# Buffer hand-back between engines in the mean-aggregation phase of a four-layer GNN kernel

A Trainium2 kernel in raw Bass, reviewed for correctness before it was run.

## The reference

~~~python
import numpy as np
import jax
import jax.numpy as jnp
def _softmax(x, axis=-1):
    return jax.nn.softmax(x, axis=axis)
def _gelu(x):
    return jax.nn.gelu(x, approximate=True)
def _silu(x):
    return jax.nn.silu(x)
def _sigmoid(x):
    return jax.nn.sigmoid(x)
def _layernorm(x, axis=-1, eps=1e-05):
    m = jnp.mean(x, axis=axis, keepdims=True)
    v = jnp.var(x, axis=axis, keepdims=True)
    return (x - m) / jnp.sqrt(v + eps)
def _scatter_add(tgt, idx, src, axis=0):
    return tgt.at[idx].add(src)
def _segment_sum(src, seg, n):
    return jax.ops.segment_sum(src, seg, n)
kernel_name = 'mk_gnn_resnorm_d4_gnn_r8_0006fc'
def setup_inputs(seed: int=0):
    np.random.seed(seed)
    _w = jnp.asarray
    def _rec_inputs():
        import jax
        import jax.numpy as jnp
        _gk = jax.random.key(seed)
        x = -0.0003713 + 1 * jax.random.normal(jax.random.fold_in(_gk, 1), (6250, 128), jnp.float32)
        _s = jax.random.randint(jax.random.fold_in(_gk, 2), (50000,), 0, 6250, jnp.int32)
        _d = jax.random.randint(jax.random.fold_in(_gk, 3), (50000,), 0, 6250, jnp.int32)
        _loop = jnp.arange(6250, dtype=jnp.int32)
        src = jnp.concatenate([_s, _d, _loop])
        dst = jnp.concatenate([_d, _s, _loop])
        _o = jnp.argsort(dst, stable=True)
        src = src[_o]
        dst = dst[_o]
        edge_weight = jax.random.uniform(jax.random.fold_in(_gk, 13), (106250,), jnp.float32, 0.0, 1)
        return (x, src, dst, edge_weight)
    x, src, dst, edge_weight = _rec_inputs()
    def _L0_gnn_setup():
        import jax, jax.numpy as jnp
        import numpy as np
        N = 12500
        E = 100000
        D = 128
        key = jax.random.key(seed)
        ks = jax.random.split(key, 12)
        s = lambda fan_in: 1.0 / np.sqrt(fan_in)
        return {'h': jax.random.normal(ks[0], (N, D), dtype=jnp.float32), 'w': jax.random.uniform(ks[1], (E,), dtype=jnp.float32), 'src': jax.random.randint(ks[2], (E,), 0, N, dtype=jnp.int32), 'dst': jax.random.randint(ks[3], (E,), 0, N, dtype=jnp.int32), 'W1': jax.random.uniform(ks[4], (2 * D + 1, D), jnp.float32, -s(2 * D + 1), s(2 * D + 1)), 'b1': jnp.zeros((D,), jnp.float32), 'W2': jax.random.uniform(ks[5], (D, D), jnp.float32, -s(D), s(D)), 'b2': jnp.zeros((D,), jnp.float32), 'U1': jax.random.uniform(ks[6], (2 * D, D), jnp.float32, -s(2 * D), s(2 * D)), 'c1': jnp.zeros((D,), jnp.float32), 'U2': jax.random.uniform(ks[7], (D, D), jnp.float32, -s(D), s(D)), 'c2': jnp.zeros((D,), jnp.float32)}
    _L0_gnn_all = _L0_gnn_setup()
    _L0_gnn_in = {k: v for k, v in _L0_gnn_all.items() if k in ('W1', 'b1', 'W2', 'b2', 'U1', 'c1', 'U2', 'c2')}
    del _L0_gnn_all
    def _L1_gnn_setup():
        import jax, jax.numpy as jnp
        import numpy as np
        N_VAR, N_FAC, N_EDGE, D = (12500, 6250, 125000, 128)
        key = jax.random.key(seed)
        ks = jax.random.split(key, 8)
        return {'variables': jax.random.normal(ks[0], (N_VAR, D), dtype=jnp.float32), 'factors': jax.random.normal(ks[1], (N_FAC, D), dtype=jnp.float32), 'senders': jax.random.randint(ks[2], (N_EDGE,), 0, N_VAR), 'receivers': jax.random.randint(ks[3], (N_EDGE,), 0, N_FAC), 'Wm': jax.random.normal(ks[4], (2 * D, D), dtype=jnp.float32) * (1.0 / np.sqrt(2 * D)), 'bm': jnp.zeros((D,), dtype=jnp.float32), 'Wc': jax.random.normal(ks[5], (2 * D, D), dtype=jnp.float32) * (1.0 / np.sqrt(2 * D)), 'bc': jnp.zeros((D,), dtype=jnp.float32)}
    _L1_gnn_all = _L1_gnn_setup()
    _L1_gnn_in = {k: v for k, v in _L1_gnn_all.items() if k in ('factors', 'Wm', 'bm', 'Wc', 'bc')}
    del _L1_gnn_all
    def _L2_gnn_setup():
        import jax, jax.numpy as jnp
        import numpy as np
        N = 6250
        E = 100000
        F_IN = 128
        HEADS = 4
        OUT_PER_HEAD = 32
        NEG_SLOPE = 0.2
        def _leaky_relu(v, slope):
            return jnp.where(v >= 0, v, slope * v)
        key = jax.random.key(seed)
        k1, k2, k3, k4, k5 = jax.random.split(key, 5)
        x = jax.random.normal(k1, (N, F_IN), dtype=jnp.float32)
        edge_index = jax.random.randint(k2, (2, E), 0, N, dtype=jnp.int64)
        limW = float(np.sqrt(6.0 / (F_IN + OUT_PER_HEAD)))
        W = jax.random.uniform(k3, (HEADS, F_IN, OUT_PER_HEAD), jnp.float32, -limW, limW)
        lima = float(np.sqrt(6.0 / (OUT_PER_HEAD + 1)))
        a_l = jax.random.uniform(k4, (HEADS, OUT_PER_HEAD), jnp.float32, -lima, lima)
        a_r = jax.random.uniform(k5, (HEADS, OUT_PER_HEAD), jnp.float32, -lima, lima)
        return {'x': x, 'edge_index': edge_index, 'W': W, 'a_l': a_l, 'a_r': a_r}
    _L2_gnn_all = _L2_gnn_setup()
    _L2_gnn_in = {k: v for k, v in _L2_gnn_all.items() if k in ('W', 'a_l', 'a_r')}
    del _L2_gnn_all
    def _L3_gnn_setup():
        import jax, jax.numpy as jnp
        import numpy as np
        N_NODES = 12500
        N_EDGES = 200000
        IN_FEAT = 128
        HID_FEAT = 128
        OUT_FEAT = 128
        def _mean_aggregate(h, src, dst, num_nodes):
            msgs = h[src]
            summed = jax.ops.segment_sum(msgs, dst, num_segments=num_nodes)
            deg = jax.ops.segment_sum(jnp.ones((src.shape[0],), h.dtype), dst, num_segments=num_nodes)
            deg = jnp.maximum(deg, 1.0)
            return summed / deg[:, None]
        key = jax.random.key(seed)
        k1, k2, k3, k4, k5 = jax.random.split(key, 5)
        x = jax.random.normal(k1, (N_NODES, IN_FEAT), dtype=jnp.float32)
        W_in = jax.random.normal(k2, (2, IN_FEAT, HID_FEAT), dtype=jnp.float32) * (1.0 / np.sqrt(IN_FEAT))
        W_out = jax.random.normal(k3, (2, HID_FEAT, OUT_FEAT), dtype=jnp.float32) * (1.0 / np.sqrt(HID_FEAT))
        src = jax.random.randint(k4, (N_EDGES,), 0, N_NODES, dtype=jnp.int32)
        dst = jax.random.randint(k5, (N_EDGES,), 0, N_NODES, dtype=jnp.int32)
        return {'x': x, 'W_in': W_in, 'W_out': W_out, 'src': src, 'dst': dst}
    _L3_gnn_all = _L3_gnn_setup()
    _L3_gnn_in = {k: v for k, v in _L3_gnn_all.items() if k in ('W_in', 'W_out')}
    del _L3_gnn_all
    return {'x': x, 'src': src, 'dst': dst, 'edge_weight': edge_weight, 'L0_gnn_W1': _L0_gnn_in['W1'], 'L0_gnn_b1': _L0_gnn_in['b1'], 'L0_gnn_W2': _L0_gnn_in['W2'], 'L0_gnn_b2': _L0_gnn_in['b2'], 'L0_gnn_U1': _L0_gnn_in['U1'], 'L0_gnn_c1': _L0_gnn_in['c1'], 'L0_gnn_U2': _L0_gnn_in['U2'], 'L0_gnn_c2': _L0_gnn_in['c2'], 'L1_gnn_factors': _L1_gnn_in['factors'], 'L1_gnn_Wm': _L1_gnn_in['Wm'], 'L1_gnn_bm': _L1_gnn_in['bm'], 'L1_gnn_Wc': _L1_gnn_in['Wc'], 'L1_gnn_bc': _L1_gnn_in['bc'], 'L2_gnn_W': _L2_gnn_in['W'], 'L2_gnn_a_l': _L2_gnn_in['a_l'], 'L2_gnn_a_r': _L2_gnn_in['a_r'], 'L3_gnn_W_in': _L3_gnn_in['W_in'], 'L3_gnn_W_out': _L3_gnn_in['W_out']}
def reference(x, src, dst, edge_weight, L0_gnn_W1, L0_gnn_b1, L0_gnn_W2, L0_gnn_b2, L0_gnn_U1, L0_gnn_c1, L0_gnn_U2, L0_gnn_c2, L1_gnn_factors, L1_gnn_Wm, L1_gnn_bm, L1_gnn_Wc, L1_gnn_bc, L2_gnn_W, L2_gnn_a_l, L2_gnn_a_r, L3_gnn_W_in, L3_gnn_W_out):
    import jax
    import jax.numpy as jnp
    def _L0_gnn_ref(h, w, src, dst, W1, b1, W2, b2, U1, c1, U2, c2):
        import jax, jax.numpy as jnp
        import numpy as np
        N = 12500
        E = 100000
        D = 128
        n = h.shape[0]
        msg_in = jnp.concatenate([h[src], h[dst], w[:, None]], axis=1)
        msg = jax.nn.relu(msg_in @ W1 + b1) @ W2 + b2
        agg = jax.ops.segment_max(msg, dst, num_segments=n)
        deg = jax.ops.segment_sum(jnp.ones((dst.shape[0],), jnp.int32), dst, num_segments=n)
        agg = jnp.where((deg > 0)[:, None], agg, jnp.zeros((), h.dtype))
        upd_in = jnp.concatenate([h, agg], axis=1)
        return jax.nn.relu(upd_in @ U1 + c1) @ U2 + c2
    def _L1_gnn_ref(variables, factors, senders, receivers, Wm, bm, Wc, bc):
        import jax, jax.numpy as jnp
        import numpy as np
        N_VAR, N_FAC, N_EDGE, D = (12500, 6250, 125000, 128)
        x_i = variables[senders]
        x_j = factors[receivers]
        x = jnp.concatenate([x_i, x_j], axis=-1)
        msg = jax.nn.relu(x @ Wm + bm)
        agg = jax.ops.segment_sum(msg, senders, num_segments=variables.shape[0])
        h = jnp.concatenate([variables, agg], axis=-1)
        h = jax.nn.relu(h @ Wc + bc)
        return variables + h
    def _L2_gnn_ref(x, edge_index, W, a_l, a_r):
        import jax, jax.numpy as jnp
        import numpy as np
        N = 6250
        E = 100000
        F_IN = 128
        HEADS = 4
        OUT_PER_HEAD = 32
        NEG_SLOPE = 0.2
        def _leaky_relu(v, slope):
            return jnp.where(v >= 0, v, slope * v)
        src, dst = (edge_index[0], edge_index[1])
        n = x.shape[0]
        Wh = jnp.einsum('nf,kfh->knh', x, W)
        e_l = jnp.einsum('knh,kh->kn', Wh, a_l)
        e_r = jnp.einsum('knh,kh->kn', Wh, a_r)
        e = _leaky_relu(e_l[:, src] + e_r[:, dst], NEG_SLOPE)
        seg_max = jax.vmap(lambda ee: jax.ops.segment_max(ee, dst, num_segments=n))(e)
        seg_max = jnp.maximum(seg_max, -1000000000.0)
        exp_e = jnp.exp(e - seg_max[:, dst])
        denom = jax.vmap(lambda ee: jax.ops.segment_sum(ee, dst, num_segments=n))(exp_e)
        alpha = exp_e / (denom[:, dst] + 1e-16)
        weighted = alpha[..., None] * Wh[:, src, :]
        out = jax.vmap(lambda w: jax.ops.segment_sum(w, dst, num_segments=n))(weighted)
        return out.transpose(1, 0, 2).reshape(n, -1)
    def _L3_gnn_ref(x, W_in, W_out, src, dst):
        import jax, jax.numpy as jnp
        import numpy as np
        N_NODES = 12500
        N_EDGES = 200000
        IN_FEAT = 128
        HID_FEAT = 128
        OUT_FEAT = 128
        def _mean_aggregate(h, src, dst, num_nodes):
            msgs = h[src]
            summed = jax.ops.segment_sum(msgs, dst, num_segments=num_nodes)
            deg = jax.ops.segment_sum(jnp.ones((src.shape[0],), h.dtype), dst, num_segments=num_nodes)
            deg = jnp.maximum(deg, 1.0)
            return summed / deg[:, None]
        n = x.shape[0]
        neigh = _mean_aggregate(x, src, dst, n)
        h = x @ W_in[0] + neigh @ W_in[1]
        h = jax.nn.relu(h)
        neigh = _mean_aggregate(h, src, dst, n)
        h = h @ W_out[0] + neigh @ W_out[1]
        return h
    edge_index = jnp.stack([src, dst])
    x = _layernorm(x + _L0_gnn_ref(x, edge_weight, src, dst, L0_gnn_W1, L0_gnn_b1, L0_gnn_W2, L0_gnn_b2, L0_gnn_U1, L0_gnn_c1, L0_gnn_U2, L0_gnn_c2), axis=-1)
    x = _layernorm(x + _L1_gnn_ref(x, L1_gnn_factors, src, dst, L1_gnn_Wm, L1_gnn_bm, L1_gnn_Wc, L1_gnn_bc), axis=-1)
    x = _layernorm(x + _L2_gnn_ref(x, edge_index, L2_gnn_W, L2_gnn_a_l, L2_gnn_a_r), axis=-1)
    x = _layernorm(x + _L3_gnn_ref(x, L3_gnn_W_in, L3_gnn_W_out, src, dst), axis=-1)
    return x
_drawn_inputs = setup_inputs
def setup_inputs(seed=0):
    import zlib
    import numpy as np
    out = dict(_drawn_inputs(seed))
    spreads = {'L0_gnn_b1': (0.0, 0.8),
     'L0_gnn_b2': (0.0, 0.455),
     'L0_gnn_c1': (0.0, 0.1),
     'L0_gnn_c2': (0.0, 0.1),
     'L1_gnn_bm': (0.0, 0.1),
     'L1_gnn_bc': (0.0, 0.375)}
    factors = {'edge_weight': 43.106, 'L0_gnn_W1': 2.922}
    for name, (base, spread) in spreads.items():
        noise = np.random.default_rng([zlib.crc32(name.encode()), seed]).standard_normal(out[name].shape)
        drawn = base * np.exp(spread * noise) if base else spread * noise
        out[name] = jnp.asarray(drawn.astype(out[name].dtype))
    for name, factor in factors.items():
        out[name] = (out[name] * factor).astype(out[name].dtype)
    return out
~~~

## The kernel before

This version failed with a data race:

~~~text
RaceCondition: Single-core race (core 0)
WRITE(hid0) without proper synchronization with prior op READ(hid0) which is PE instruction #10624, but this WRITE is only synchronized with PE instructions through #10622.
Prior Instruction I-17821 :  PE Matmult out=[dt.float32@bank4_set:[[512, 128], [1, 128]]] in=[dt.float32@hid0_set:[[512, 128], [1, 128]], dt.float32@scan0_set:[[512, 128], [1, 128]]] start_tensor_calc=False stop_tensor_calc=False tile_size=(128, 128) tile_position=(0, 0) 
Current Instruction I-18176 : DVE TensorScalarPtr out=[dt.float32@hid0_set:[[512, 128], [1, 512]]] in=[dt.float32@den0_set:[[512, 128], [1, 512]], dt.float32@row_no_set:[[1, 128], [1, 1]], dt.float32@prod0_set:[[512, 128], [1, 512]]] op0=AluOpType.is_equal reverse0=False op1=AluOpType.mult reverse1=False apply_transpose=False is_tensor_scalar_addr=False is_scalar_tensor_tensor=True is_tensor_tensor_scan=False negate_second_output=False  update:S[v_done]++1
~~~

Parts that the change does not touch are left out, as marked.

~~~python
from contextlib import ExitStack
import concourse.bass as bass
from concourse import mybir
P = 128
E = 106250
N = 6250
F = 128
HEADS = 4
HID = F // HEADS
EB = 512
CT = EB // P
NB = -(-E // EB)
NB += -NB % CT
EP = NB * EB
T = EP // P
TC = -(-T // P)
TL = T - (TC - 1) * P
NG = -(-N // EB)
NT = NG * CT
NP = NT * P
SLOTS = 4
STRETCH = 8
PAIR = 2 * P
RING = 8
assert NB % (2 * STRETCH) == 0 and STRETCH * CT * 4 == P
BIG = 3.0e38
FAR = 1.0e6
LN_EPS = 1e-5
ALU = mybir.AluOpType
ACT = mybir.ActivationFunctionType
# ... lines 31 to 56 left out
def gnn_program(nc, a, out):
    ctx = ExitStack()
    def sb(name, shape, dt=F32):
        return ctx.enter_context(nc.sbuf_tensor(name, shape, dt))
    def ps(name):
        return ctx.enter_context(nc.psum_tensor(name, [P, EB], F32))
    def sem(name):
        return ctx.enter_context(nc.semaphore(name))
    def dram(name, shape, dt=F32):
        return nc.dram_tensor(name, shape, dt, kind="Internal").ap()
    with ctx:
# ... lines 68 to 112 left out
        RT = STRETCH * CT
        NS = NB // STRETCH
# ... lines 115 to 197 left out
        with ExitStack() as pctx:
            def psb(name, shape, dt=F32):
                return pctx.enter_context(nc.sbuf_tensor(name, shape, dt))
# ... lines 201 to 229 left out
            def psem(name):
                return pctx.enter_context(nc.semaphore(name))
# ... lines 232 to 258 left out
            with nc.Block() as block:
# ... lines 260 to 351 left out
                def _(act):
# ... lines 353 to 357 left out
                    def fill(q, s):
                        if not (isinstance(q, int) and q == 0 and s == 0):
                            act.wait_ge(zeroed, 32)
                            act.sem_inc(zeroed, -32)
# ... lines 362 to 365 left out
                    def load(q, s):
                        if isinstance(q, int) and q * SLOTS + s == NG - 1:
                            act.wait_ge(fac_last_ready, 1)
                            act.sem_inc(fac_last_ready, -1)
# ... lines 370 to 376 left out
                    def store(q, s):
                        if not (isinstance(q, int) and q == 0 and s < 2):
                            act.wait_ge(fac_stored[s % 2], 16)
                            act.sem_inc(fac_stored[s % 2], -16)
# ... lines 381 to 581 left out
                def _(pe):
# ... lines 583 to 612 left out
                    def turn(q, s):
                        pe.wait_ge(fac_in[s], 16)
                        pe.sem_inc(fac_in[s], -16)
                        t = fac_last if isinstance(q, int) and q * SLOTS + s == NG - 1 else recv[s]
                        for c in range(CT):
                            ins = pe.transpose(bank[5 + s % 2][:, c * P:(c + 1) * P], t[:, c, :], ident[:, :])
# ... lines 619 to 659 left out
        def node_phase(k):
# ... lines 661 to 681 left out
            with nc.Block() as block:
# ... lines 683 to 732 left out
                def _(v):
# ... lines 734 to 767 left out
                    def update(q, s):
                        x, y, new = x_nm[:, part(q, s, 2, CT), :], y_nm[s][:, :, :], x_new[s][:, :, :]
                        if not gathers:
                            chain(v.tensor_copy(new, x))
                            v.sem_inc(n_x, 1)
                            return
                        if k == 4 and not (isinstance(q, int) and q == 0):
                            v.wait_ge(n_stored[s], 16)
                            v.sem_inc(n_stored[s], -16)
# ... lines 777 to 803 left out
                    def normalize(q, s):
# ... lines 805 to 807 left out
                        chain(v.reciprocal(rstd[:, :], std[s][:, :]))
                        if k == 3 and not (isinstance(q, int) and q == 0):
                            v.wait_ge(n_stored[s], 16)
                            v.sem_inc(n_stored[s], -16)
# ... lines 812 to 824 left out
                    def receivers(q, s):
                        if not (isinstance(q, int) and q == 0):
                            v.wait_ge(n_recv_stored[s], 16)
                            v.sem_inc(n_recv_stored[s], -16)
# ... lines 829 to 861 left out
                def _(act):
# ... lines 863 to 894 left out
                    def table(q, s):
                        if not (isinstance(q, int) and q == 0):
                            act.wait_ge(n_stored[s], 16)
                            act.sem_inc(n_stored[s], -16)
# ... lines 899 to 958 left out
        def edge_phase(k):
# ... lines 960 to 966 left out
            with nc.Block() as block:
# ... lines 968 to 1053 left out
                def _(act):
# ... lines 1055 to 1071 left out
                    def keep_rows(q, s):
                        act.wait_ge(e_back, 1)
                        act.sem_inc(e_back, -1)
                        act.sem_inc(e_scan_free, 1)
                        if not (isinstance(q, int) and q == 0):
                            act.wait_ge(stored[s], 16)
                            act.sem_inc(stored[s], -16)
# ... lines 1079 to 1132 left out
        def attention_phase():
            U, SB = 2 * STRETCH, STRETCH
            fac_ps, wv_ps, back_ps, er_ps, cb = bank[0:2], bank[2:4], bank[4:6], bank[6], bank[7]
            R = SB * CT
            firsts_before, scatters = started["firsts"], started["scatter"]
            with nc.Block() as block:
# ... lines 1139 to 1246 left out
                def _(act):
                    def chain(ins):
                        ins.then_inc(a_done, 1)
                        act.wait_ge(a_done, 1)
                        act.sem_inc(a_done, -1)
                    def indices(q, s):
                        act.activation(idx[s][:, :], src_cols[:, part(q, s, U, CT)], ACT.Copy).then_inc(t_idx, 1)
                    def stretch(q, s):
                        if s % SB != SB - 1:
                            return
                        b = s // SB
                        act.wait_ge(t_below, 1)
                        act.sem_inc(t_below, -1)
                        act.activation(weight_c[:, :], below_c[:, :], ACT.Exp, scale=-1.0).then_inc(a_done, 1)
                        act.activation(factor_c[b][:, :], drop_c[:, :], ACT.Exp, scale=-1.0).then_inc(a_done, 1)
                        act.wait_ge(a_done, 2)
                        act.sem_inc(a_done, -2)
                        act.sem_inc(t_exp_p, 1)
                        act.sem_inc(t_exp_v, 1)
                        act.wait_ge(t_sumT, 1)
                        act.sem_inc(t_sumT, -1)
                        chain(act.activation(sum_em[b][:, :], cb[:, 0:P], ACT.Copy))
                        act.sem_inc(t_cb_free, 1)
                    def keep_weighted(q, s):
                        act.wait_ge(e_msg, 1)
                        act.sem_inc(e_msg, -1)
                        act.sem_inc(t_gath_free, 1)
                        act.wait_ge(e_hid_free, 1)
                        act.sem_inc(e_hid_free, -1)
                        chain(act.activation(hid[s % 2][:, :], wv_ps[s % 2][:, :], ACT.Copy))
                        act.sem_inc(e_msg_free, 1)
                        act.sem_inc(e_hid, 1)
                    def keep_rows(q, s):
                        act.wait_ge(e_back, 1)
                        act.sem_inc(e_back, -1)
                        act.sem_inc(e_scan_free, 1)
                        if not (isinstance(q, int) and q * U + s < SLOTS):
                            act.wait_ge(stored[s % SLOTS], 16)
                            act.sem_inc(stored[s % SLOTS], -16)
                        act.activation(rows[s % SLOTS][:, :, 0:F], back_ps[s % 2][:, :].rearrange("p (c f) -> p c f", f=F), ACT.Copy).then_inc(a_done, 1)
                        lo = (s % SB) * CT * HEADS
                        act.activation(rows[s % SLOTS][:, :, F:F + HEADS], sum_em[s // SB][:, lo:lo + CT * HEADS].rearrange("p (c h) -> p c h", h=HEADS), ACT.Copy).then_inc(a_done, 1)
                        act.wait_ge(a_done, 2)
                        act.sem_inc(a_done, -2)
                        act.sem_inc(e_back_free, 1)
                        act.sem_inc(e_rows, 1)
                    steps(act, NB, U, (9 + 7, keep_weighted), (11 + 7, keep_rows), (0, indices), (1 + 7, stretch))
                    for s in range(SLOTS):
                        act.wait_ge(stored[s], 16)
                        act.sem_inc(stored[s], -16)
                @block.vector
                def _(v):
                    for s in range(2):
                        v.wait_ge(scattered[s], 16 * CT * scatters * ((NG + 1 - s) // 2))
                    v.sem_inc(n_scat_all, 1)
                    def chain(ins):
                        ins.then_inc(v_done, 1)
                        v.wait_ge(v_done, 1)
                        v.sem_inc(v_done, -1)
                    v.wait_ge(t_marks, 16 * (2 * HEADS + 1))
                    v.sem_inc(t_marks, -(16 * (2 * HEADS + 1)))
                    def same_receiver(q, s):
                        v.wait_ge(meta_in[s % SLOTS], 16)
                        v.sem_inc(meta_in[s % SLOTS], -16)
                        v.wait_ge(e_same_free, 1)
                        v.sem_inc(e_same_free, -1)
                        v.tensor_tensor(same[s % 2][:, :, :], meta[s % SLOTS][:, 1, :].rearrange("p (c e) -> p c e", e=P),
                                        rank_cols[:, part(q, s, U, CT)].unsqueeze(2).to_broadcast([P, CT, P]), ALU.is_equal).then_inc(e_same, 1)
                    def scores(q, s):
                        v.wait_ge(t_er, 1)
                        v.sem_inc(t_er, -1)
                        v.sem_inc(e_recv_free, 1)
                        v.sem_inc(e_same_free, 1)
                        v.sem_inc(e_meta_free, 1)
                        lo = (s % SB) * CT * HEADS
                        v.wait_ge(t_gathered[s], (q + 1) * (16 * CT))
                        chain(v.tensor_tensor(em[s // SB][:, lo:lo + CT * HEADS].rearrange("p (c h) -> p c h", h=HEADS),
                                              gath[s][:, :, F:F + HEADS], er_ps[:, 0:CT * HEADS].rearrange("p (c h) -> p c h", h=HEADS), ALU.add))
                        v.sem_inc(t_er_free, 1)
                    def stretch(q, s):
                        if s % SB != SB - 1:
                            return
                        b = s // SB
                        bar, first = bar_c[:, part(q, b, 2, 1), :].rearrange("p o e -> p (o e)"), first_c[:, part(q, b, 2, 1), :].rearrange("p o e -> p (o e)")
                        chain(v.scalar_tensor_tensor(em[b][:, :], em[b][:, :], 0.2, em[b][:, :], ALU.mult, ALU.max))
                        v.sem_inc(t_em, 1)
                        v.wait_ge(t_scoreT, 1)
                        v.sem_inc(t_scoreT, -1)
                        scoreT = cb[:, 0:P]
                        chain(v.tensor_tensor_scan(max_in[:, :], bar, scoreT, -BIG, ALU.add, ALU.max))
                        chain(v.tensor_scalar(spread[:, 0:R], tile_of[:, :], max_in[:, P - 1:P], None, ALU.mult))
                        v.sem_inc(t_last, 1)
                        v.wait_ge(t_lastT, 1)
                        v.sem_inc(t_lastT, -1)
                        chain(v.tensor_tensor_scan(max_carry[:, 1:R + 1], last_bar[:, part(q, b, 2, R)], cb[0:HEADS, P:P + R], max_carry[:, 0:1], ALU.add, ALU.max))
                        v.sem_inc(t_carry, 1)
                        v.wait_ge(t_carryT, 1)
                        v.sem_inc(t_carryT, -1)
                        chain(v.tensor_tensor(spread[:, 0:R], cb[:, 160:160 + R], tile_of[:, :], ALU.mult))
                        v.reduce_sum(max_c[:, 0:1], spread[:, 0:R], mybir.AxisListType.X).then_inc(v_done, 1)
                        v.tensor_copy(max_carry[:, 0:1], max_carry[:, R:R + 1]).then_inc(v_done, 1)
                        v.wait_ge(v_done, 2)
                        v.sem_inc(v_done, -2)
                        chain(v.scalar_tensor_tensor(max_c[:, 1:P + 1], first, max_c[:, 0:1], max_in[:, :], ALU.add, ALU.max))
                        v.scalar_tensor_tensor(below_c[:, :], max_c[:, 1:P + 1], -1e9, scoreT, ALU.max, ALU.subtract).then_inc(v_done, 1)
                        v.scalar_tensor_tensor(drop_c[:, :], max_c[:, 0:P], -1e9, bar, ALU.max, ALU.add).then_inc(v_done, 1)
                        v.wait_ge(v_done, 2)
                        v.sem_inc(v_done, -2)
                        chain(v.scalar_tensor_tensor(drop_c[:, :], max_c[:, 1:P + 1], -1e9, drop_c[:, :], ALU.max, ALU.subtract))
                        v.sem_inc(t_below, 1)
                        v.wait_ge(t_exp_v, 1)
                        v.sem_inc(t_exp_v, -1)
                        v.tensor_tensor_scan(sum_in[:, :], factor_c[b][:, :], weight_c[:, :], 0.0, ALU.mult, ALU.add).then_inc(v_done, 1)
                        v.tensor_tensor_scan(left_c[:, :], factor_c[b][:, :], zero_c[:, :], 1.0, ALU.mult, ALU.add).then_inc(v_done, 1)
                        v.wait_ge(v_done, 2)
                        v.sem_inc(v_done, -2)
                        v.tensor_scalar(spread[:, 0:R], tile_of[:, :], sum_in[:, P - 1:P], None, ALU.mult).then_inc(v_done, 1)
                        v.tensor_scalar(spread[:, R:2 * R], tile_of[:, :], left_c[:, P - 1:P], None, ALU.mult).then_inc(v_done, 1)
                        v.wait_ge(v_done, 2)
                        v.sem_inc(v_done, -2)
                        v.sem_inc(t_dlast, 1)
                        v.wait_ge(t_dlastT, 1)
                        v.sem_inc(t_dlastT, -1)
                        v.tensor_copy(weight_em[b][:, :], cb[:, 192:192 + P]).then_inc(v_done, 1)
                        v.tensor_copy(last_c[:, :], cb[0:HEADS, 320:320 + 2 * R]).then_inc(v_done, 1)
                        v.wait_ge(v_done, 2)
                        v.sem_inc(v_done, -2)
                        chain(v.tensor_tensor_scan(sum_carry[:, 1:R + 1], last_c[:, R:2 * R], last_c[:, 0:R], sum_carry[:, 0:1], ALU.mult, ALU.add))
                        v.sem_inc(t_dcarry, 1)
                        v.wait_ge(t_dcarryT, 1)
                        v.sem_inc(t_dcarryT, -1)
                        chain(v.tensor_tensor(spread[:, 0:R], cb[:, 384:384 + R], tile_of[:, :], ALU.mult))
                        v.reduce_sum(carried[:, :], spread[:, 0:R], mybir.AxisListType.X).then_inc(v_done, 1)
                        v.tensor_copy(sum_carry[:, 0:1], sum_carry[:, R:R + 1]).then_inc(v_done, 1)
                        v.wait_ge(v_done, 2)
                        v.sem_inc(v_done, -2)
                        chain(v.scalar_tensor_tensor(sum_c[:, :], left_c[:, :], carried[:, 0:1], sum_in[:, :], ALU.mult, ALU.add))
                        v.sem_inc(t_sum, 1)
                    def weigh(q, s):
                        lo = (s % SB) * CT * HEADS
                        w = weight_em[s // SB][:, lo:lo + CT * HEADS].rearrange("p (c h) -> p c h", h=HEADS).unsqueeze(3).to_broadcast([P, CT, HEADS, HID])
                        wh_rows = gath[s][:, :, 0:F].rearrange("p c (h d) -> p c h d", h=HEADS)
                        v.tensor_tensor(wh_rows, wh_rows, w, ALU.mult).then_inc(t_weighted, 1)
                    def add_up(q, s):
                        v.wait_ge(e_pre, 1)
                        v.sem_inc(e_pre, -1)
                        v.wait_ge(e_hid, 1)
                        v.sem_inc(e_hid, -1)
                        v.wait_ge(e_scan_free, 1)
                        v.sem_inc(e_scan_free, -1)
                        chain(v.tensor_tensor_scan(scan[s % 2][:, :], fac_ps[s % 2][:, :], hid[s % 2][:, :], scan[1 - s % 2][:, EB - 1:EB], ALU.mult, ALU.add))
                        v.sem_inc(e_pre_free, 1)
                        v.sem_inc(e_hid_free, 1)
                        v.sem_inc(e_scan, 1)
                    steps(v, NB, U, (9, weigh), (10, add_up), (0, same_receiver), (1, scores), (1, stretch))
        m_gathered = [sem(f"m_gathered{s}") for s in range(RING)]
        m_idx = sem("m_idx"); m_landed = sem("m_landed"); m_marks = sem("m_marks")
        m_hot = sem("m_hot"); m_sum = sem("m_sum"); m_bank_free = sem("m_bank_free")
        g_rank_in = [sem(f"g_rank_in{s}") for s in range(2)]; g_rank_free = sem("g_rank_free")
        g_share = sem("g_share"); g_window = sem("g_window"); g_window_free = sem("g_window_free")
        g_product_ps = sem("g_product_ps"); g_product_free = sem("g_product_free"); g_product = sem("g_product")
        g_rows_ps = sem("g_rows_ps"); g_rows_free = sem("g_rows_free")
        g_hid_ps = sem("g_hid_ps"); g_hid_free = sem("g_hid_free")
        g_var = sem("g_var"); g_std = sem("g_std"); g_out = sem("g_out"); g_stored = [sem(f"g_stored{s}") for s in range(2)]
        def mean_sweep(k):
            with nc.Block() as block:
                @block.gpsimd
                def _(pool):
                    last_row = pool.to_reg(NP - 1)
                    def gather(q, s):
                        pool.wait_ge(m_idx, 1)
                        pool.sem_inc(m_idx, -1)
                        for c in range(CT):
                            pool.indirect_dma_start(out=gath[s][:, c, 0:F], out_offset=None, in_=send_d[:, :],
                                                    in_offset=bass.IndirectOffsetOnAxis(ap=idx[s][:, c:c + 1], axis=0),
                                                    bounds_check=last_row, oob_is_err=False).then_inc(m_gathered[s], 16)
                    steps(pool, NB, RING, (0, gather))
                @block.sync
                def _(sp):
                    if k == 4:
                        sp.dma_start(pair_rank, pair_rank_d[:, :]).then_inc(m_marks, 16)
                        with nc.allow_non_contiguous_dma("one word of each pair"):
                            sp.dma_start(pair_base, pair_base_d[:, :].rearrange("o (t j) -> o t j", j=2)[:, :, 0]).then_inc(m_marks, 16)
                @block.scalar
                def _(act):
                    def landed(q, s):
                        act.wait_ge(m_landed, 1)
                        act.sem_inc(m_landed, -1)
                    def indices(q, s):
                        act.activation(idx[s][:, :], src_cols[:, part(q, s, RING, CT)], ACT.Copy).then_inc(m_idx, 1)
                    steps(act, NB, RING, (RING, landed), (0, indices))
                @block.tensor
                def _(pe):
                    def add_rows(q, s):
                        pe.wait_ge(m_hot, 1)
                        pe.sem_inc(m_hot, -1)
                        pe.wait_ge(m_bank_free, 1)
                        pe.sem_inc(m_bank_free, -1)
                        pe.wait_ge(m_gathered[s], (q + 1) * (16 * CT) + 16 * CT * (NB // RING) * (k - 4))
                        for c in range(CT):
                            at = slice(c // 2 * PAIR, (c // 2 + 1) * PAIR)
                            ins = pe.matmul(bank[s % 4][:, at], gath[s][:, c, 0:F], hot[s % 2][:, c, :], start=c % 2 == 0, stop=c % 2 == 1)
                        ins.then_inc(m_sum, 1)
                    steps(pe, NB, RING, (0, add_rows))
                @block.vector
                def _(v):
                    def chain(ins):
                        ins.then_inc(v_done, 1)
                        v.wait_ge(v_done, 1)
                        v.sem_inc(v_done, -1)
                    if k == 4:
                        v.wait_ge(m_marks, 32)
                    v.sem_inc(m_bank_free, 4)
                    chain(v.memset(total[:, :], 0.0))
                    def one_hot(q, s):
                        v.tensor_tensor(hot[s % 2], column_no[:, :].unsqueeze(1).to_broadcast([P, CT, PAIR]),
                                        pair_rank[:, part(q, s, RING, CT)].unsqueeze(2).to_broadcast([P, CT, PAIR]), ALU.is_equal).then_inc(m_hot, 1)
                    def add_up(q, s):
                        at = [v.value_load(pair_base[0:1, part(q, 2 * s + j, 2 * RING, 1)], min_val=0, max_val=N) for j in range(2)]
                        v.wait_ge(m_sum, 1)
                        v.sem_inc(m_sum, -1)
                        v.sem_inc(m_landed, 1)
                        for j in range(2):
                            to = total[:, bass.ds(at[j], PAIR)]
                            chain(v.tensor_tensor(to, to, bank[s % 4][:, j * PAIR:(j + 1) * PAIR], ALU.add))
                        v.sem_inc(m_bank_free, 1)
                    steps(v, NB, RING, (2, add_up), (0, one_hot))
                    v.wait_ge(m_bank_free, 4)
                    v.sem_inc(m_bank_free, -4)
        def mean_phase(k):
            wx, wa = (w_in[:, 0, :], w_in[:, 1, :]) if k == 4 else (w_out[:, 0, :], w_out[:, 1, :])
            product_ps, rows_ps, hid_ps = bank[0:2], bank[2:4], bank[4:6]
            whole = N // P
            with nc.Block() as block:
                @block.sync
                def _(sp):
                    sp.sem_inc(g_rank_free, 2)
                    def load(q, s):
                        sp.wait_ge(g_rank_free, 1)
                        sp.sem_inc(g_rank_free, -1)
                        sp.dma_start(node_rank[s][:, :], node_rank_d[0, part(q, s, 2, EB)].partition_broadcast(P)).then_inc(g_rank_in[s], 16)
                        sp.dma_start(node_share[s][:, :], node_share_d[0, part(q, s, 2, EB)].partition_broadcast(P)).then_inc(g_rank_in[s], 16)
                    def store(q, s):
                        sp.wait_ge(g_out, 1)
                        sp.sem_inc(g_out, -1)
                        if k == 4:
                            sp.dma_start(send_d[part(q, s, 2, EB), :].rearrange("(t p) f -> p t f", p=P), y_nm[s][:, :, :]).then_inc(g_stored[s], 16)
                        elif isinstance(q, int) and q * 2 + s == NG - 1:
                            sp.dma_start(out[whole * P:N, :], x_nm[0:N - whole * P, whole, :]).then_inc(out_done, 16)
                        else:
                            sp.dma_start(out[part(q, s, 2, EB), :].rearrange("(t p) f -> p t f", p=P), x_nm[:, part(q, s, 2, CT), :]).then_inc(out_done, 16)
                    straight(NG, 2, (0, load), (3, store))
                    if k == 5:
                        sp.wait_ge(out_done, 16 * NG)
                @block.scalar
                def _(act):
                    def chain(ins):
                        ins.then_inc(a_done, 1)
                        act.wait_ge(a_done, 1)
                        act.sem_inc(a_done, -1)
                    def take_window(q, s):
                        at = [act.value_load(tile_rank[0:1, part(q, CT * s + c, 2 * CT, 1)], min_val=0, max_val=N + 1) for c in range(CT)]
                        act.wait_ge(g_window_free, 1)
                        act.sem_inc(g_window_free, -1)
                        for c in range(CT):
                            act.activation(window[s][:, c, :], total[:, bass.ds(at[c], P)], ACT.Copy).then_inc(a_done, 1)
                        act.wait_ge(a_done, CT)
                        act.sem_inc(a_done, -CT)
                        act.sem_inc(g_window, 1)
                    def keep_product(q, s):
                        act.wait_ge(g_product_ps, 1)
                        act.sem_inc(g_product_ps, -1)
                        act.sem_inc(g_window_free, 1)
                        act.wait_ge(g_product_free, 1)
                        act.sem_inc(g_product_free, -1)
                        act.activation(product_r[s][:, :], product_ps[s][:, :], ACT.Copy).then_inc(g_product, 1)
                    def hidden(q, s):
                        act.wait_ge(g_hid_ps, 1)
                        act.sem_inc(g_hid_ps, -1)
                        chain(act.activation(xT[:, part(q, s, 2, EB)], hid_ps[s][:, :], ACT.Relu))
                        act.sem_inc(g_hid_free, 1)
                    def deviation(q, s):
                        act.wait_ge(g_var, CT)
                        act.sem_inc(g_var, -CT)
                        act.activation(std[s][:, :], mv[s][:, :, 1], ACT.Sqrt, bias=eps[:, 0:1]).then_inc(g_std, 1)
                    act.sem_inc(g_window_free, 2)
                    act.sem_inc(g_product_free, 2)
                    act.sem_inc(g_hid_free, 2)
                    straight(NG, 2, (3, hidden if k == 4 else deviation), (1, keep_product), (0, take_window))
                    act.wait_ge(g_window_free, 2)
                    act.sem_inc(g_window_free, -2)
                    act.wait_ge(g_product_free, 2)
                    act.sem_inc(g_product_free, -2)
                    act.wait_ge(g_hid_free, 2)
                    act.sem_inc(g_hid_free, -2)
                @block.tensor
                def _(pe):
                    def by_rank(q, s):
                        pe.wait_ge(g_window, 1)
                        pe.sem_inc(g_window, -1)
                        for c in range(CT):
                            ins = pe.matmul(product_ps[s][:, c * P:(c + 1) * P], window[s][:, c, :], wa, start=True, stop=True)
                        ins.then_inc(g_product_ps, 1)
                    def by_node(q, s):
                        pe.wait_ge(g_product, 1)
                        pe.sem_inc(g_product, -1)
                        pe.wait_ge(g_share, 1)
                        pe.sem_inc(g_share, -1)
                        pe.wait_ge(g_rows_free, 1)
                        pe.sem_inc(g_rows_free, -1)
                        for c in range(CT):
                            at = slice(c * P, (c + 1) * P)
                            pe.matmul(rows_ps[s][:, at], xT[:, part(q, CT * s + c, 2 * CT, P)], wx, start=True, stop=False)
                            ins = pe.matmul(rows_ps[s][:, at], share[s][:, at], product_r[s][:, at], start=False, stop=True)
                        ins.then_inc(g_rows_ps, 1)
                        if k == 5:
                            return
                        pe.wait_ge(g_hid_free, 1)
                        pe.sem_inc(g_hid_free, -1)
                        pe.matmul(hid_ps[s][:, :], wx, xT[:, part(q, s, 2, EB)], start=True, stop=False)
                        for c in range(CT):
                            at = slice(c * P, (c + 1) * P)
                            ins = pe.matmul(hid_ps[s][:, at], product_r[s][:, at], share[s][:, at], start=False, stop=c == CT - 1)
                        ins.then_inc(g_hid_ps, 1)
                    straight(NG, 2, (1, by_node), (0, by_rank))
                @block.vector
                def _(v):
                    def chain(ins, n=1):
                        ins.then_inc(v_done, 1)
                        v.wait_ge(v_done, n)
                        v.sem_inc(v_done, -n)
                    def shares(q, s):
                        v.wait_ge(g_rank_in[s], 32)
                        v.sem_inc(g_rank_in[s], -32)
                        chain(v.scalar_tensor_tensor(share[s][:, :], node_rank[s][:, :], row_no[:, 0:1], node_share[s][:, :], ALU.is_equal, ALU.mult))
                        v.sem_inc(g_share, 1)
                        v.sem_inc(g_rank_free, 1)
                    def rows_of(s):
                        return rows_ps[s][:, :].rearrange("p (t f) -> p t f", f=F)
                    def table(q, s):
                        if not (isinstance(q, int) and q == 0):
                            v.wait_ge(g_stored[s], 16)
                            v.sem_inc(g_stored[s], -16)
                        v.wait_ge(g_rows_ps, 1)
                        v.sem_inc(g_rows_ps, -1)
                        chain(v.tensor_scalar(y_nm[s][:, :, :], rows_of(s), 0.0, None, ALU.max))
                        v.sem_inc(g_rows_free, 1)
                        v.sem_inc(g_product_free, 1)
                        v.sem_inc(g_out, 1)
                    def update(q, s):
                        y = y_nm[s][:, :, :]
                        v.wait_ge(g_rows_ps, 1)
                        v.sem_inc(g_rows_ps, -1)
                        chain(v.tensor_tensor(y, x_nm[:, part(q, s, 2, CT), :], rows_of(s), ALU.add))
                        v.sem_inc(g_rows_free, 1)
                        v.sem_inc(g_product_free, 1)
                        for c in range(CT):
                            v.bn_stats(stats[:, c, :], y[:, c, :]).then_inc(v_done, 1)
                        v.wait_ge(v_done, CT)
                        v.sem_inc(v_done, -CT)
                        for c in range(CT):
                            v.bn_aggr(mv[s][:, c, :], stats[:, c, :]).then_inc(g_var, 1)
                    def normalize(q, s):
                        v.wait_ge(g_std, 1)
                        v.sem_inc(g_std, -1)
                        chain(v.reciprocal(rstd[:, :], std[s][:, :]))
                        for c in range(CT):
                            v.tensor_scalar(x_nm[:, part(q, CT * s + c, 2 * CT, 1), :], y_nm[s][:, c:c + 1, :], mv[s][:, c, 0:1], rstd[:, c:c + 1],
                                            ALU.subtract, ALU.mult).then_inc(v_done, 1)
                        v.wait_ge(v_done, CT)
                        v.sem_inc(v_done, -CT)
                        v.sem_inc(g_out, 1)
                    v.sem_inc(g_rows_free, 2)
                    if k == 4:
                        straight(NG, 2, (2, table), (0, shares))
                        for s in range(2):
                            v.wait_ge(g_stored[s], 16)
                            v.sem_inc(g_stored[s], -16)
                    else:
                        straight(NG, 2, (3, normalize), (2, update), (0, shares))
                    v.wait_ge(g_rows_free, 2)
                    v.sem_inc(g_rows_free, -2)
        node_phase(0)
        for k in range(1, 4):
            if k == 3:
                attention_phase()
            else:
                edge_phase(k)
            started["firsts"] += TC
            node_phase(k)
        for k in (4, 5):
            mean_sweep(k)
            mean_phase(k)
_INS = ['x', 'src', 'dst', 'edge_weight', 'L0_gnn_W1', 'L0_gnn_b1', 'L0_gnn_W2', 'L0_gnn_b2', 'L0_gnn_U1', 'L0_gnn_c1',
        'L0_gnn_U2', 'L0_gnn_c2', 'L1_gnn_factors', 'L1_gnn_Wm', 'L1_gnn_bm', 'L1_gnn_Wc', 'L1_gnn_bc', 'L2_gnn_W',
        'L2_gnn_a_l', 'L2_gnn_a_r', 'L3_gnn_W_in', 'L3_gnn_W_out']
def kernel(**inputs):
    import numpy as _np
    import concourse.bacc as _bacc
    from concourse import mybir as _mybir
    from concourse.bass_utils import run_bass_kernel_spmd as _run
    nc = _bacc.Bacc("TRN2", target_bir_lowering=False, num_devices=1)
    arrays, args = {}, {}
    for name in _INS:
        array = _np.ascontiguousarray(inputs[name])
        arrays[f"in_{name}_dram"] = array
        args[name] = nc.dram_tensor(f"in_{name}_dram", array.shape, _mybir.dt.from_np(array.dtype), kind="ExternalInput").ap()
    out = nc.dram_tensor("out_0_dram", (N, F), F32, kind="ExternalOutput").ap()
    gnn_program(nc, args, out)
    r = _run(nc, [arrays], core_ids=[0])
    return r.results[0]["out_0_dram"]
~~~

## The change

In the first mean layer (`k == 4`), the Tensor engine reads `share[s]` and `product_r[s]` twice: once for the node-major rows and once for the transposed hidden state. The change holds both buffers until the second use has finished. The Scalar engine's `hidden` step, which waits for that use, now returns the product slot through `g_product_free` and the share slot through a new semaphore, `g_share_free`. The Vector engine waits for the share slot from the third block on, and drains the two remaining counts at the end of the phase.

~~~diff
--- before.py
+++ after.py
@@ -1402,9 +1402,9 @@
         m_gathered = [sem(f"m_gathered{s}") for s in range(RING)]
         m_idx = sem("m_idx"); m_landed = sem("m_landed"); m_marks = sem("m_marks")
         m_hot = sem("m_hot"); m_sum = sem("m_sum"); m_bank_free = sem("m_bank_free")
         g_rank_in = [sem(f"g_rank_in{s}") for s in range(2)]; g_rank_free = sem("g_rank_free")
-        g_share = sem("g_share"); g_window = sem("g_window"); g_window_free = sem("g_window_free")
+        g_share = sem("g_share"); g_share_free = sem("g_share_free"); g_window = sem("g_window"); g_window_free = sem("g_window_free")
         g_product_ps = sem("g_product_ps"); g_product_free = sem("g_product_free"); g_product = sem("g_product")
         g_rows_ps = sem("g_rows_ps"); g_rows_free = sem("g_rows_free")
         g_hid_ps = sem("g_hid_ps"); g_hid_free = sem("g_hid_free")
         g_var = sem("g_var"); g_std = sem("g_std"); g_out = sem("g_out"); g_stored = [sem(f"g_stored{s}") for s in range(2)]
@@ -1522,8 +1522,10 @@
                         act.activation(product_r[s][:, :], product_ps[s][:, :], ACT.Copy).then_inc(g_product, 1)
                     def hidden(q, s):
                         act.wait_ge(g_hid_ps, 1)
                         act.sem_inc(g_hid_ps, -1)
+                        act.sem_inc(g_product_free, 1)
+                        act.sem_inc(g_share_free, 1)
                         chain(act.activation(xT[:, part(q, s, 2, EB)], hid_ps[s][:, :], ACT.Relu))
                         act.sem_inc(g_hid_free, 1)
                     def deviation(q, s):
                         act.wait_ge(g_var, CT)
@@ -1577,8 +1579,11 @@
                         v.sem_inc(v_done, -n)
                     def shares(q, s):
                         v.wait_ge(g_rank_in[s], 32)
                         v.sem_inc(g_rank_in[s], -32)
+                        if k == 4 and 2 * q + s >= 2:
+                            v.wait_ge(g_share_free, 1)
+                            v.sem_inc(g_share_free, -1)
                         chain(v.scalar_tensor_tensor(share[s][:, :], node_rank[s][:, :], row_no[:, 0:1], node_share[s][:, :], ALU.is_equal, ALU.mult))
                         v.sem_inc(g_share, 1)
                         v.sem_inc(g_rank_free, 1)
                     def rows_of(s):
@@ -1590,9 +1595,8 @@
                         v.wait_ge(g_rows_ps, 1)
                         v.sem_inc(g_rows_ps, -1)
                         chain(v.tensor_scalar(y_nm[s][:, :, :], rows_of(s), 0.0, None, ALU.max))
                         v.sem_inc(g_rows_free, 1)
-                        v.sem_inc(g_product_free, 1)
                         v.sem_inc(g_out, 1)
                     def update(q, s):
                         y = y_nm[s][:, :, :]
                         v.wait_ge(g_rows_ps, 1)
@@ -1618,8 +1622,10 @@
                         v.sem_inc(g_out, 1)
                     v.sem_inc(g_rows_free, 2)
                     if k == 4:
                         straight(NG, 2, (2, table), (0, shares))
+                        v.wait_ge(g_share_free, 2)
+                        v.sem_inc(g_share_free, -2)
                         for s in range(2):
                             v.wait_ge(g_stored[s], 16)
                             v.sem_inc(g_stored[s], -16)
                     else:
~~~

## The check

The check is the build for the chip, then a run in the instruction-level simulator with its race detector on. The run must end, and the outputs must be finite and agree with the reference within bounds. The ways it can end:

A. it passes
B. a data race: two accesses to the same memory (SBUF, PSUM or DRAM) that nothing orders, a PSUM bank conflict among them
C. a semaphore race: a wait that different increments can meet, or an increment or clear that is not ordered with a wait and can change what the wait sees
D. deadlock or hang: instructions wait on each other for ever, whether the build finds the cycle, the simulator stops, or the run times out
E. NaN or inf turns up in an output or on the way
F. wrong values: finite, but they differ from the reference by more than the check allows
G. a read of memory that was never written or still holds another tile's data, or an access out of bounds
H. the build refuses the kernel: no space, an operand or instruction that the hardware rules do not allow, or a check of the builder such as low-precision accumulation
I. the chip stops the program with an error

## The review, before the run

`NG` is 13. `straight` is not shown. Its name, and tests such as `q * 2 + s == NG - 1`, suggest that it unrolls in Python with integer `q`, so `2 * q + s >= 2` is taken as a build-time test.

**The reported race on `share`.** `by_node(j)` reads `share[s]` in its hidden matmuls, and the last of these carries `ins.then_inc(g_hid_ps, 1)`. `hidden(j)` waits on that and then raises `g_share_free`. `shares(j+2)` waits on `g_share_free` before it writes. The path is closed.

**`product_r`.** `keep_product(j+2)` now needs `g_product_free` from `hidden(j)`, which follows the same matmuls. For `k == 5` there are no hidden matmuls, and `update` still returns the slot after `g_rows_ps`. Safe.

**Counts for `k == 4`.**
- `g_share_free`: 13 increments, 11 waits in `shares`, 2 drained, leaving 0.
- `g_product_free`: 2 + 13 − 13 − 2 = 0.
- `g_hid_free`, `g_rows_free` and `g_window_free` also end at 0.
- `g_stored[0]`: 7 stores against 6 waits and one drain. `g_stored[1]`: 6 against 5 and one.

**Deadlock.** ACT step i runs `hidden(i-3)`, `keep_product(i-1)`, `take_window(i)`. `keep_product(2)` at step 3 needs a slot from `hidden(0)`, which runs first in that step and needs only `by_node(0)` at PE step 1. `shares(2)` needs the same `hidden(0)`, which does not depend on `shares(2)`. The pattern repeats with no cycle.

**PSUM.** Products use banks 0–1, rows 2–3, hidden 4–5. `by_rank(j+2)` follows `by_node(j+1)`, which waited for `keep_product(j+1)`, so its bank has been read. Rows and hidden banks are guarded by `g_rows_free` and `g_hid_free`. Safe.

**Statistics in `k == 5`.** `stats`, `mv` and `std` are ordered through `g_var` and `g_std`, because `normalize(j)` precedes `update(j+1)`. The last store writes 6250 − 6144 = 106 rows. Safe.

**`share` in `k == 5`.** `update(j-2)` waits on `g_rows_ps` before `shares(j)` on the same engine. Safe.

**`g_rank_free`: least trusted.** Each call of `mean_phase` starts with `sp.sem_inc(g_rank_free, 2)`. The 13 loads take 13 counts and the 13 `shares` return 13, so the phase ends at 2. Nothing drains it, unlike the other slot counters. Semaphores carry over between blocks here: `m_gathered` is waited with an offset of `(k - 4)`, and the other slot counters are emptied by hand.

The second call, `k == 5`, therefore begins with 2 + 2 = 4 credits for two slots. `load(0)` to `load(3)` all pass `sp.wait_ge(g_rank_free, 1)` at once, and no store stands before them on SP until step 3.

`load(2)` writes `node_rank[0]` and `node_share[0]` without waiting for `shares(0)` to read them, or even for `load(0)` to land. The Trainium skill's page "DMA: Bandwidth & Descriptors" says that two DMAs on one queue are not ordered in their writes. SP never waits on `g_rank_in`, and with the spare credits its wait on `g_rank_free` does not stand behind `shares(0)`, so no completion wait orders them here.

On the reading side, `v.wait_ge(g_rank_in[s], 32)` can then be met by a mix of the four DMAs of `load(0)` and `load(2)`. `shares(0)` would read `node_rank[0]` with nothing ordering that read against the write from `load(2)`.

The earlier run stopped inside `mean_phase(4)`, so this second call has not been exercised. The change does not touch this counter. The missing line is a wait for 2 and a decrement of 2 on `g_rank_free` after SP's `straight`.

The detector should name the unordered write to the buffers behind `node_rank[0]`. It could instead complain first about the mixed increments on `g_rank_in[0]`. Wrong values would follow only if neither were caught.

**Build.** One more semaphore is added. The total is not visible, but nothing suggests that the limit is near.

Chances: A 9%, B 70%, C 12%, D 3%, E 1%, F 2%, G 1%, H 1%, I 1%.

Forecast: B.

## The result

The version failed with a data race.

~~~text
RaceCondition: Single-core race (core 0)
WRITE(den0) without proper synchronization with prior op WRITE(den0) that updates g_rank_in0 to 16, but this WRITE only waited on g_rank_in0 >= 0 since its last clear or decrement (272 increments before that are not counted). Both are SDMA packets (numbered per (queue, engine) ring, over the whole run, in the order their producers registered them): prior is packets on HWDGE queue of SP (qSPDynamicHW) engines 0,1,2,3,4,5,6,7,8,9,10,11,12,13,14,15 (#2321 on engine 0); current is packets on HWDGE queue of SP (qSPDynamicHW) engines 0,1,2,3,4,5,6,7,8,9,10,11,12,13,14,15 (#2325 on engine 0): same ri [cut]
Prior Instruction I-19898 :  SP DMACopy out=[dt.float32@den0_set:[[512, 128], [1, 512]]] in=[dt.float32@node_rank_set:[[0, 128], [1, 512]]] queue=qSPDynamicHW mode=Copy oob_is_err=True cce_op=AluOpType.bypass single_packet=False ant_dge_precooked=True  update:S[g_rank_in0]+=16
Current Instruction I-19906 :  SP DMACopy out=[dt.float32@den0_set:[[512, 128], [1, 512]]] in=[dt.float32@node_rank_set+1024:[[0, 128], [1, 512]]] queue=qSPDynamicHW mode=Copy oob_is_err=True cce_op=AluOpType.bypass single_packet=False ant_dge_precooked=True  update:S[g_rank_in0]+=16
~~~

## The repair

A later version passed the same check. Against the failing version:

~~~diff
--- before.py
+++ after.py
@@ -1490,18 +1490,20 @@
                         sp.wait_ge(g_out, 1)
                         sp.sem_inc(g_out, -1)
                         if k == 4:
                             sp.dma_start(send_d[part(q, s, 2, EB), :].rearrange("(t p) f -> p t f", p=P), y_nm[s][:, :, :]).then_inc(g_stored[s], 16)
                         elif isinstance(q, int) and q * 2 + s == NG - 1:
                             sp.dma_start(out[whole * P:N, :], x_nm[0:N - whole * P, whole, :]).then_inc(out_done, 16)
                         else:
                             sp.dma_start(out[part(q, s, 2, EB), :].rearrange("(t p) f -> p t f", p=P), x_nm[:, part(q, s, 2, CT), :]).then_inc(out_done, 16)
                     straight(NG, 2, (0, load), (3, store))
+                    sp.wait_ge(g_rank_free, 2)
+                    sp.sem_inc(g_rank_free, -2)
                     if k == 5:
                         sp.wait_ge(out_done, 16 * NG)
                 @block.scalar
                 def _(act):
                     def chain(ins):
                         ins.then_inc(a_done, 1)
                         act.wait_ge(a_done, 1)
                         act.sem_inc(a_done, -1)
                     def take_window(q, s):
~~~

## Why

**The fault.** The slot counter `g_rank_free` is filled at the start of every call of `mean_phase` and never emptied at the end. The line is `sp.sem_inc(g_rank_free, 2)`, on the Sync engine. In the loop, each `load` takes one count and each `shares` returns one with `v.sem_inc(g_rank_free, 1)`.

`NG` is 13, so the first call (`k == 4`) ends at 2 + 13 − 13 = 2. The second call (`k == 5`) adds 2 more. It starts with 4 credits for a pair of buffers.

**Order of events in the second call.**
1. `load` of block 0 sends its two DMAs into `node_rank[0]` and `node_share[0]`, raising `g_rank_in[0]`.
2. `load` of block 1 does the same for slot 1.
3. `load` of block 2 meets `sp.wait_ge(g_rank_free, 1)` with two credits left. It can pass before any `shares` has run, and it sends a DMA into `node_rank[0]` again.

With the right count, that third wait is met only by `shares` of block 0. That step has itself waited on `v.wait_ge(g_rank_in[s], 32)`, so the wait would carry the landing of the first load back to SP. With spare credits it carries nothing.

**How this matches the message.** The memory is `den0`. The first failure's message shows `den0` in the operand place of `node_rank[s]`, in the `shares` step that rewrites the buffer read by the matmul into `bank4`, which is `hid_ps[0]`, so the slot is 0. The prior write reads from `node_rank_set` and the current one from `node_rank_set+1024`. 1024 is two blocks of `EB = 512`, so these are blocks 0 and 2.

The numbers I-19898 and I-19906 differ by 8. Each `load` is four instructions (wait, decrement, two DMAs), so two loads apart with no store between is exactly 8.

The call is the second one. One call puts 7 × 32 = 224 on `g_rank_in[0]`, and the message speaks of 272 increments. The clause "only waited on g_rank_in0 >= 0" says that SP had learned nothing of the first load's completion.

**Relation to the change under test.** The `g_rank_free` lines are the same before and after it. The earlier race was on `hid0`, the destination of `shares`, against a matmul into `bank4`. That bank is `hid_ps[0]`, which `mean_phase` uses only for `k == 4`. The run now reaches the second call, so the new `g_share_free` and the moved `g_product_free` did their work. They uncovered the older fault and did not cause this one.

**The repair.** It adds `sp.wait_ge(g_rank_free, 2)` and `sp.sem_inc(g_rank_free, -2)` after `straight(NG, 2, (0, load), (3, store))`. The wait is met once all 13 `shares` have returned their counts. The decrement then leaves 0, so the next call starts with 2. The wait of block 2 can then be met only by a real return, which orders the rewrite behind both the landing of the first data and its reading. This is a cure: the missing order now exists, and nothing is hidden from the checker. The printed diff has no other lines. The version passed the check.

**Not settled.** The message does not say how its 272 is made up. The first call accounts for 224. The prior write, block 0's first DMA, is said to bring the count to 16 without those 272, so they seem to come before it, and where the other 48 come from is not shown. Whether either of the two new lines would do alone was not run.

## On a chip

It would be a real hazard on a chip: block 2's ranks and shares may overwrite slot 0 before `shares` has used block 0's, and the wait for 32 on `g_rank_in[0]` may be met by completions of both loads, giving wrong values. This rests on the code and on the Trainium skill's page "DMA: Bandwidth & Descriptors", which says that DMAs on one queue are not ordered in their writes and that two in flight on one semaphore can satisfy a wait early. No chip run is shown.

## The review in hindsight

The forecast was right, and it named the cause. The deciding step was to carry the count past the end of the phase: "The 13 loads take 13 counts and the 13 `shares` return 13, so the phase ends at 2. Nothing drains it". It then added the next call's increment, "2 + 2 = 4 credits for two slots", and picked out `load(2)` writing `node_rank[0]` without waiting "for `load(0)` to land". That is the pair of writes the tool printed.

It looked beyond the lines the change touched, and noted that the earlier failure in `mean_phase(4)` had kept the second call from ever running. The missing two lines it proposed are the ones in the repair.

The review also described the read by `shares(0)` against the write from `load(2)`. The detector reported the two writes, which the review had put first. Both hazards follow from the same surplus.

## What to carry to other kernels

When a phase is called more than once and primes a slot counter at its start, add up the counter over the whole call and check that it ends at the value it had before the priming. A leftover equal to the number of slots doubles the credits on the next call, and the producer may then overwrite buffers in flight. After a repair of a race in an early call, check the later calls too, because the first failure may have kept them from running. Compare sibling counters: here the other slot counters in the phase were drained and this one was not.
